# A change to a kernel

A Trainium2 kernel in Tile for eight cores. Each change is traced through the code before it is run; then its result is given, and at the end why.

## The inputs

From the reference program:

~~~python
kernel_name = 'mk_seq_preln_d1_jaxref_r4_29c9e0'
_drawn_inputs = setup_float32
def setup_float32(seed: int=0):
    np.random.seed(seed)
    _w = jnp.asarray
    def _L0_attn_setup():
        import jax, jax.numpy as jnp
        import numpy as np
        NUM_HEADS = 16
        def _l2_normalize_complex(z):
            n = jnp.sqrt(jnp.sum(jnp.abs(z) ** 2, axis=-1, keepdims=True))
            return z / n
        key = jax.random.key(0)
        k1, k2, k3, k4 = jax.random.split(key, 4)
        B, S, D = (4, 1024, 512)
        scale = 1.0 / np.sqrt(D)
        return {'x': jax.random.normal(k1, (B, S, D), dtype=jnp.float32), 'W_q': jax.random.normal(k2, (D, D), dtype=jnp.float32) * scale, 'W_kv': jax.random.normal(k3, (D, D), dtype=jnp.float32) * scale, 'W_o': jax.random.normal(k4, (D, D), dtype=jnp.float32) * scale}
    _L0_attn_in = _L0_attn_setup()
    def _L0_ffn_setup():
        import jax, jax.numpy as jnp
        import numpy as np
        B, S, H, I = (1, 64, 512, 1536)
        def _quantized_matmul(x, w, scale):
            wq = w.astype(jnp.float8_e4m3fn).astype(x.dtype)
            y = jnp.einsum('bsi,io->bso', x, wq)
            return y * scale
        key = jax.random.key(0)
        ks = jax.random.split(key, 7)
        return {'x': jax.random.normal(ks[0], (B, S, H), dtype=jnp.float32), 'gate_w': jax.random.normal(ks[1], (H, I), dtype=jnp.float32) * 0.02, 'up_w': jax.random.normal(ks[2], (H, I), dtype=jnp.float32) * 0.02, 'down_w': jax.random.normal(ks[3], (I, H), dtype=jnp.float32) * 0.02, 'gate_scale': jax.random.uniform(ks[4], (I,), dtype=jnp.float32, minval=0.5, maxval=1.5), 'up_scale': jax.random.uniform(ks[5], (I,), dtype=jnp.float32, minval=0.5, maxval=1.5), 'down_scale': jax.random.uniform(ks[6], (H,), dtype=jnp.float32, minval=0.5, maxval=1.5)}
    _L0_ffn_in = _L0_ffn_setup()
    _d = {'L0_attn_x': _L0_attn_in['x'], 'L0_attn_W_q': _L0_attn_in['W_q'], 'L0_attn_W_kv': _L0_attn_in['W_kv'], 'L0_attn_W_o': _L0_attn_in['W_o'], 'L0_ffn_gate_w': _L0_ffn_in['gate_w'], 'L0_ffn_up_w': _L0_ffn_in['up_w'], 'L0_ffn_down_w': _L0_ffn_in['down_w'], 'L0_ffn_gate_scale': _L0_ffn_in['gate_scale'], 'L0_ffn_up_scale': _L0_ffn_in['up_scale'], 'L0_ffn_down_scale': _L0_ffn_in['down_scale']}
    _x0 = _d['L0_attn_x']
    _d['L0_attn_x'] = jax.random.normal(jax.random.fold_in(jax.random.key(0), 1), (4, 512, 512), dtype=_x0.dtype)
    del _x0
    return _d
def setup_float32(seed=0):
    import zlib
    import numpy as np
    out = dict(_drawn_inputs(seed))
    spreads = {}
    factors = {}
    for name, (base, spread) in spreads.items():
        noise = np.random.default_rng([zlib.crc32(name.encode()), seed]).standard_normal(out[name].shape)
        drawn = base * np.exp(spread * noise) if base else spread * noise
        out[name] = jnp.asarray(drawn.astype(out[name].dtype))
    for name, factor in factors.items():
        out[name] = (out[name] * factor).astype(out[name].dtype)
    return out
def setup_inputs():
    return {k: jnp.asarray(v).astype(jnp.bfloat16) for k, v in setup_float32(0).items()}
~~~

## The kernel

This version passes the check below.

~~~python
import numpy as np
from concourse import mybir
from concourse.libnrt import (
    PhysicalAddress,
    get_dma_mask_from_physical,
    logical_to_physical_core_id,
)
BF = mybir.dt.bfloat16
F32 = mybir.dt.float32
U16 = mybir.dt.uint16
I32 = mybir.dt.int32
ACTF = mybir.ActivationFunctionType
ALU = mybir.AluOpType
AB = ("core_a", "core_b")
ALL = ("core_a", "core_b", "hbm")
def input_shard_spec():
    return {
        "L0_attn_x": (AB, "hbm", None),
        "L0_attn_W_q": ("hbm", AB),
        "L0_attn_W_o": (ALL, None),
        "L0_ffn_gate_w": ("hbm", AB),
        "L0_ffn_up_w": ("hbm", AB),
        "L0_ffn_down_w": (AB, "hbm"),
        "L0_ffn_down_scale": ("hbm",),
        "L0_ffn_up_scale": (AB,),
    }
def _bf16(a):
    import ml_dtypes
    return np.ascontiguousarray(a.astype(ml_dtypes.bfloat16))
def _constants():
    n = np.arange(32)
    re = np.zeros((32, 16))
    im = np.zeros((32, 16))
    g_rr = np.zeros((16, 32))
    g_ii = np.zeros((16, 32))
    g_x = np.zeros((16, 32))
    alt = (-1.0) ** n
    re[:, 0] = 1 / np.sqrt(32)
    im[:, 0] = alt / np.sqrt(32)
    g_rr[0] = 1 / 32
    g_ii[0] = alt / 32
    for j in range(1, 16):
        c = np.cos(2 * np.pi * j * n / 32)
        s = np.sin(2 * np.pi * j * n / 32)
        re[:, j] = np.sqrt(2 / 32) * c
        im[:, j] = -np.sqrt(2 / 32) * s
        g_rr[j] = c / 32
        g_ii[j] = -c / 32
        g_x[j] = -s / 32
    fwd = np.zeros((128, 128))
    for h in range(4):
        for r, m in enumerate((re, im)):
            fwd[h * 32 : h * 32 + 32, r * 64 + h * 16 : r * 64 + h * 16 + 16] = m
    inv = np.zeros((128, 3, 128))
    for h in range(4):
        for half in range(2):
            r = slice(half * 64 + h * 16, half * 64 + h * 16 + 16)
            for t, g in enumerate((g_rr, g_ii, g_x)):
                inv[r, t, h * 32 : h * 32 + 32] = g
    ones = np.kron(np.eye(8), np.ones((16, 16)))
    return _bf16(np.concatenate([np.eye(128), fwd, ones, inv.reshape(128, 384)], axis=1))
def _phys(arm, rank):
    lg = arm.logical - arm.logical % 8 + rank
    return logical_to_physical_core_id(lg, arm.node_id_4 & 1, trn_type="TRN2")
def _mask(arm, src, dst):
    return get_dma_mask_from_physical(_phys(arm, src), _phys(arm, dst))
def _send(cc, arm, dst, out_ap, in_ap, sem):
    pa = PhysicalAddress.from_phys(_phys(arm, dst), node_id=arm.node_id_4)
    cc.remote_dma(
        out_ap,
        in_ap,
        remote_sem=sem,
        pid=pa.pnc,
        routing_id=pa.rid,
        dma_engine_mask=_mask(arm, arm.logical % 8, dst),
    )
def kernel(tc, ins, outs):
    nc = tc.nc
    x_d, wq_d, wkv_d, wo_d = (ins["L0_attn_" + k] for k in ("x", "W_q", "W_kv", "W_o"))
    gw_d, uw_d, dw_d = (ins["L0_ffn_" + k] for k in ("gate_w", "up_w", "down_w"))
    gs_d, us_d, ds_d = (ins["L0_ffn_" + k] for k in ("gate_scale", "up_scale", "down_scale"))
    out = outs[0]
    const_d = nc.inline_tensor(_constants(), name="const_tab")
    ET = mybir.EngineType
    with (
        tc.sbuf_pool(name="w", bufs=1) as wp,
        tc.sbuf_pool(name="work", bufs=2) as sp,
        tc.psum_pool(name="pt", bufs=2) as pt,
        tc.psum_pool(name="pa", bufs=4) as pa,
        tc.psum_pool(name="po", bufs=1) as po,
        tc.manual_schedule(engines={ET.PE, ET.Activation, ET.DVE, ET.SP, ET.Pool}),
    ):
        qall, oall = (wp.tile([128, 8, 256], BF, name=n) for n in ("qall", "oall"))
        gall = [wp.tile([128, 8, 256], BF, name=f"gall{j}") for j in range(3)]
        uall = [wp.tile([128, 8, 256], BF, name=f"uall{j}") for j in range(3)]
        dall = wp.tile([128, 8, 768], BF, name="dall")
        carry = wp.tile([128, 4], F32, name="carry")
        yall = [wp.tile([128, 8, w], BF, name=f"yall{i}") for i, w in enumerate((512, 256, 256))]
        x_sb = wp.tile([128, 2, 512], BF, name="x_sb")
        const = wp.tile([128, 768], BF, name="const")
        raw = {k: wp.tile([128, 768], BF, name="raw_" + k) for k in "gud"}
        wraw = {"q": wp.tile([128, 2, 128], BF, name="w_q"), "o": wp.tile([64, 512], BF, name="w_o")}
        wkv_sb = wp.tile([128, 4, 512], BF, name="wkv_sb")
        dsc = wp.tile([128, 256], BF, name="dsc")
        scl = wp.tile([12, 128], BF, name="scl")
        ush = wp.tile([128, 3], F32, name="ush")
        ush_raw = wp.tile([128, 3], BF, name="ush_raw")
        ident, fwd, ones = const[:, 0:128], const[:, 128:256], const[:, 256:384]
        inv = const[:, 384:768].rearrange("p (t n) -> p t n", t=3)
        nc.sync.dma_start(out=x_sb[:, 0, :], in_=x_d[0, 0:128, :])
        nc.scalar.dma_start(out=const[:, 0:256], in_=const_d[:, 0:256])
        nc.sync.dma_start(out=x_sb[:, 1, :], in_=x_d[0, 128:256, :])
        nc.gpsimd.dma_start(out=wraw["q"][:], in_=wq_d[:, :].rearrange("(c p) d -> p c d", p=128))
        for q, h in ((nc.scalar, 0), (nc.sync, 1)):
            w = slice(h * 256, h * 256 + 256)
            q.dma_start(out=wkv_sb[:, :, w], in_=wkv_d[:, w].rearrange("(c p) d -> p c d", p=128))
        nc.gpsimd.dma_start(out=wraw["o"][:], in_=wo_d[:, :])
        nc.sync.dma_start(out=const[:, 256:768], in_=const_d[:, 256:768])
        nc.sync.dma_start(out=raw["g"][:].rearrange("p (k i) -> p k i", k=2), in_=gw_d[:, :].rearrange("(k p) i -> p k i", p=128))
        nc.sync.dma_start(out=raw["u"][:].rearrange("p (k i) -> p k i", k=2), in_=uw_d[:, :].rearrange("(k p) i -> p k i", p=128))
        nc.scalar.preload_act_table_set("natural_log_exp_and_others")
        warm = wp.tile([128, 512], BF, name="warm")
        zero = wp.tile([128, 4], F32, name="zero")
        eps = wp.tile([128, 1], F32, name="eps")
        nc.vector.memset(warm[:], 0.0)
        nc.vector.memset(zero[:], 0.0)
        nc.vector.memset(eps[:], 1e-5)
        mhalf = wp.tile([128, 1], F32, name="mhalf")
        nc.vector.memset(mhalf[:], -0.5)
        def warmup(n, pool=po, tag="o1"):
            ps = pool.tile([128, 512], F32, tag=tag, name="warm_ps")
            for k in range(n):
                nc.tensor.matmul(ps[:], lhsT=warm[:, 0:128], rhs=warm[:], start=k == 0, stop=k == n - 1)
        warmup(6)
        cc_cm = tc.collective(
            replica_groups=[list(range(8))],
            shared_outs=[qall[:], oall[:], dall[:], carry[:], *(t[:] for t in (*gall, *uall, *yall))],
            sems=14,
        )
        with cc_cm as cc:
            def gather(dst, src, i):
                inc = cc.remote_dma_broadcast_einops(
                    dst, src, remote_sem=cc.sems[i], repeat="R p f -> S p R f"
                )
                cc.wait_inc(cc.sems[i], inc, acquire=[dst])
            st = wp.tile([128, 2, 6], F32, name="st1")
            mv = wp.tile([128, 2, 2], F32, name="mv1")
            rs = wp.tile([128, 2], F32, name="rs1")
            xn = wp.tile([128, 2, 512], BF, name="xn1")
            xnT = wp.tile([128, 4, 256], BF, name="xnT")
            def stats(i):
                nc.vector.bn_stats(out=st[:, i, :], in_=x_sb[:, i, :])
                nc.vector.bn_aggr(out=mv[:, i, :], in_=st[:, i, :])
                nc.scalar.activation(out=rs[:, i : i + 1], in_=mv[:, i, 1:2], func=ACTF.Ln, bias=eps[:])
                nc.scalar.activation(out=rs[:, i : i + 1], in_=rs[:, i : i + 1], func=ACTF.Exp, scale=-0.5)
            def apply(i):
                nc.vector.tensor_scalar(
                    out=xn[:, i, :], in0=x_sb[:, i, :], scalar1=mv[:, i, 0:1], scalar2=rs[:, i : i + 1],
                    op0=ALU.subtract, op1=ALU.mult,
                )
            def turn(i):
                ps = pt.tile([128, 4, 128], BF, tag="tp", name="tp")
                for k in range(4):
                    nc.tensor.transpose(ps[:, k, :], xn[:, i, k * 128 : (k + 1) * 128], ident)
                return ps
            wsh = {k: wp.tile([128, 256], BF, name="wsh_" + k) for k in wraw}
            def prep(k, tag, evac):
                if k == "o":
                    ps = po.tile([128, 4, 64], BF, tag=tag, name="ps_wo")
                    for m in range(4):
                        nc.tensor.transpose(ps[:, m, :], wraw[k][:, m * 128 : (m + 1) * 128], ident[0:64, 0:64])
                else:
                    ps = po.tile([128, 2, 2, 64], F32, tag=tag, name="ps_w")
                    for c in range(2):
                        nc.tensor.matmul(
                            ps[:, :, c, :],
                            lhsT=wraw[k][:, c, :],
                            rhs=fwd.rearrange("p (r f) -> p r f", r=2),
                            start=True,
                            stop=True,
                        )
                evac(out=wsh[k][:], in_=ps[:].rearrange("p a b -> p (a b)" if k == "o" else "p r c f -> p (r c f)"))
            wkvT = wp.tile([128, 4, 512], BF, name="wkvT")
            def prep_kv(m, evac):
                ps = pa.tile([128, 2, 2, 2, 64], F32, tag="acc", name="ps_w")
                for c in range(4):
                    nc.tensor.matmul(
                        ps[:, c // 2, :, c % 2, :],
                        lhsT=wkv_sb[:, c, m * 128 : (m + 1) * 128],
                        rhs=fwd.rearrange("p (r f) -> p r f", r=2),
                        start=True,
                        stop=True,
                    )
                evac(out=wkvT[:, m, :], in_=ps[:].rearrange("p a b c d -> p (a b c d)"))
            stats(0)
            prep("q", "o0", nc.scalar.copy)
            gather(qall[:], wsh["q"][:], 1)
            nc.gpsimd.dma_start(out=raw["d"][:].rearrange("p (j n) -> p j n", j=3), in_=dw_d[:, :].rearrange("(j p) n -> p j n", p=128))
            nc.gpsimd.dma_start(out=dsc[:], in_=ds_d[:].unsqueeze(0).to_broadcast([128, 256]))
            nc.gpsimd.dma_start(out=scl[:], in_=gs_d[:].rearrange("(c p) -> c p", p=128))
            nc.gpsimd.dma_start(out=ush_raw[:], in_=us_d[:].rearrange("(j p) -> p j", p=128))
            warmup(1)
            nc.vector.bn_stats(out=st[:, 1, :], in_=x_sb[:, 1, :])
            nc.vector.bn_aggr(out=mv[:, 1, :], in_=st[:, 1, :])
            apply(0)
            nc.scalar.activation(out=rs[:, 1:2], in_=mv[:, 1, 1:2], func=ACTF.Ln, bias=eps[:])
            nc.scalar.activation(out=rs[:, 1:2], in_=rs[:, 1:2], func=ACTF.Exp, scale=-0.5)
            prep_kv(0, nc.scalar.copy)
            t0 = turn(0)
            apply(1)
            nc.vector.tensor_copy(out=xnT[:, :, 0:128], in_=t0[:])
            prep_kv(1, nc.scalar.copy)
            t1 = turn(1)
            nc.vector.tensor_copy(out=xnT[:, :, 128:256], in_=t1[:])
            prep_kv(2, nc.scalar.copy)
            prep_kv(3, nc.vector.tensor_copy)
            prep("o", "o0", nc.scalar.copy)
            gather(oall[:], wsh["o"][:], 2)
            qt = {k: [wp.tile([128, 768], BF, name=n + k) for n in ("ex_", "mg_", "t_", "q_")] for k in "gud"}
            dus = wp.tile([128, 768], BF, name="dus")
            def down_scales():
                nc.scalar.copy(out=ush[:], in_=ush_raw[:])
                for j in range(3):
                    nc.scalar.activation(
                        out=dus[:, j * 256 : (j + 1) * 256], in_=dsc[:], func=ACTF.Copy, scale=ush[:, j : j + 1]
                    )
            def quantize(k, step):
                ex, mg, t, q = qt[k]
                eng = nc.vector if k == "g" else nc.gpsimd
                if step == 0:
                    nc.vector.tensor_scalar(
                        out=ex[:].bitcast(U16), in0=raw[k][:].bitcast(U16), scalar1=0x7F80, scalar2=None, op0=ALU.bitwise_and
                    )
                elif step == 1:
                    nc.vector.tensor_scalar(
                        out=mg[:], in0=ex[:], scalar1=2.0**-6, scalar2=24.0, op0=ALU.max, op1=ALU.mult
                    )
                elif step == 2:
                    eng.tensor_tensor(out=t[:], in0=raw[k][:], in1=mg[:], op=ALU.add)
                elif step == 3:
                    o, a, b = q[:], t[:], mg[:]
                    if k != "d":
                        o = o.rearrange("p (j k i) -> p j k i", j=3, k=2)
                        a, b = (v.rearrange("p (k j i) -> p j k i", j=3, k=2) for v in (a, b))
                    eng.tensor_tensor(out=o, in0=a, in1=b, op=ALU.subtract)
                else:
                    eng.tensor_tensor(out=q[:], in0=q[:], in1=dus[:], op=ALU.mult)
            def gather_gu(which, j):
                dst, k, sem = (gall, "g", 4) if which == 0 else (uall, "u", 7)
                gather(dst[j][:], qt[k][3][:, j * 256 : (j + 1) * 256], sem + j)
            def project(kind, g, r, st, banks):
                ps = banks[r][:, g, :] if len(banks) == 2 else banks[2 * g + r][:]
                st[r] = ps
                for k in range(4):
                    f0 = g * 256 + r * 128
                    lhsT = wkvT[:, k, f0 : f0 + 128] if kind == "kv" else qall[:, 2 * k + g, r * 128 : (r + 1) * 128]
                    nc.tensor.matmul(ps, lhsT=lhsT, rhs=xnT[:, k, :], start=k == 0, stop=k == 3)
            def square(st, r):
                st["sq", r] = sp.tile([128, 256], BF, tag=f"sq{r}", name="sq")
                nc.scalar.activation(out=st["sq", r][:], in_=st[r], func=ACTF.Square)
            def norm_sum(st):
                st["pn"] = pn = pt.tile([128, 256], F32, tag="tp", name="pn")
                for r in range(2):
                    nc.tensor.matmul(pn[:], lhsT=ones, rhs=st["sq", r][:], start=r == 0, stop=r == 1)
            def norm_ln(st):
                st["ln"] = sp.tile([128, 256], F32, tag="ln", name="ln")
                nc.scalar.activation(out=st["ln"][:], in_=st["pn"][:], func=ACTF.Ln)
            def norm_exp(st):
                st["rn"] = sp.tile([128, 256], F32, tag="rn", name="rn")
                nc.scalar.activation(out=st["rn"][:], in_=st["ln"][:], func=ACTF.Exp, scale=-0.5)
            ka, kb, qa, qb = {}, {}, {}, {}
            tot = wp.tile([128, 4], F32, name="tot")
            kn = [wp.tile([128, 2, 256], BF, name=f"kn{g}") for g in range(2)]
            cs = {(g, i): wp.tile([128, 2, 128], BF, name=f"cs{g}{i}") for g in range(2) for i in range(2)}
            qn = [wp.tile([128, 2, 256], BF, name=f"qn{g}") for g in range(2)]
            def keys(g, kv):
                for r in range(2):
                    nc.vector.scalar_tensor_tensor(
                        out=kn[g][:, r, :], in0=kv[r], scalar=1.0, in1=kv["rn"][:],
                        op0=ALU.mult, op1=ALU.mult, accum_out=tot[:, 2 * g + r : 2 * g + r + 1],
                    )
            def queries(g, qp):
                for r in range(2):
                    nc.vector.tensor_tensor(out=qn[g][:, r, :], in0=qp[r], in1=qp["rn"][:], op=ALU.mult)
            def scan(g, i, parts=(0, 1)):
                for r in parts:
                    n = kn[g][:, r, i * 128 : (i + 1) * 128]
                    nc.vector.tensor_tensor_scan(
                        out=cs[g, i][:, r, :], data0=n, data1=n,
                        initial=cs[g, 0][:, r, 127:128] if i else 0.0, op0=ALU.add, op1=ALU.bypass,
                    )
            quantize("u", 0)
            quantize("u", 1)
            kbanks = [pa.tile([128, 2, 256], F32, tag="acc", name="ps_k") for _ in range(2)]
            qbanks = [pa.tile([128, 256], F32, tag="acc", name="ps_q") for _ in range(2)]
            qbanks += [po.tile([128, 256], F32, tag=f"o{r}", name="ps_q") for r in range(2)]
            project("kv", 0, 0, ka, kbanks)
            square(ka, 0)
            project("kv", 0, 1, ka, kbanks)
            square(ka, 1)
            project("kv", 1, 0, kb, kbanks)
            square(kb, 0)
            norm_sum(ka)
            norm_ln(ka)
            project("kv", 1, 1, kb, kbanks)
            square(kb, 1)
            norm_exp(ka)
            project("q", 0, 0, qa, qbanks)
            norm_sum(kb)
            square(qa, 0)
            norm_ln(kb)
            norm_exp(kb)
            project("q", 0, 1, qa, qbanks)
            square(qa, 1)
            project("q", 1, 0, qb, qbanks)
            square(qb, 0)
            norm_sum(qa)
            norm_ln(qa)
            project("q", 1, 1, qb, qbanks)
            square(qb, 1)
            norm_exp(qa)
            norm_sum(qb)
            norm_ln(qb)
            norm_exp(qb)
            quantize("u", 2)
            quantize("u", 3)
            quantize("g", 0)
            quantize("g", 1)
            quantize("g", 2)
            quantize("g", 3)
            quantize("d", 0)
            quantize("d", 1)
            keys(0, ka)
            keys(1, kb)
            for arm in tc.SwitchCoreId([ET.Pool]):
                r = arm.logical % 8
                if r % 2 == 0:
                    _send(cc, arm, r + 1, carry[:], tot[:], cc.sems[3])
                    _send(cc, arm, r, carry[:], zero[:], cc.sems[3])
                m = _mask(arm, r - r % 2, r)
                cc.wait_inc(cc.sems[3], bin(m).count("1"), acquire=[carry[:]])
            gather_gu(0, 0)
            gather_gu(1, 0)
            gather_gu(0, 1)
            gather_gu(1, 1)
            scan(0, 0)
            scan(1, 0)
            queries(0, qa)
            queries(1, qb)
            quantize("d", 2)
            gather_gu(0, 2)
            gather_gu(1, 2)
            for g in range(2):
                for r in range(2):
                    c, b = cs[g, 0][:, r, :], carry[:, g * 2 + r : g * 2 + r + 1]
                    if g or not r:
                        nc.scalar.activation(out=c, in_=c, func=ACTF.Identity, bias=b)
                    else:
                        nc.vector.tensor_scalar(out=c, in0=c, scalar1=b, scalar2=None, op0=ALU.add)
            pss = pt.tile([128, 12], BF, tag="tp", name="pss")
            nc.tensor.transpose(pss[:], scl[:], ident[0:12, 0:12])
            scT = wp.tile([128, 12], F32, name="scT")
            nc.scalar.copy(out=scT[:], in_=pss[:])
            warmup(5, pa, "acc")
            vT = [wp.tile([128, 2, 2, 128], BF, name=f"vT{i}") for i in range(2)]
            x1 = [wp.tile([128, 512], F32, name=f"x1_{i}") for i in range(2)]
            xn2T = [wp.tile([128, 4, 128], BF, name=f"xn2T{i}") for i in range(2)]
            wos, prods, vps = [[], []], {}, [None, None]
            def products(i, g, eng):
                tk = slice(i * 128, (i + 1) * 128)
                c = cs[g, i]
                pr = sp.tile([128, 2, 2, 128], BF, tag=f"pr{g}", name="pr")
                for a in range(2):
                    eng.tensor_tensor(
                        out=pr[:, a, :, :], in0=c[:], in1=qn[g][:, a, tk].unsqueeze(1).to_broadcast([128, 2, 128]),
                        op=ALU.mult,
                    )
                prods[i, g] = pr
            def inverse(i, g):
                if g == 0:
                    vps[i] = [pa.tile([128, 2, 128], F32, tag="acc", name="ps_v") for _ in range(2)]
                pr = prods[i, g]
                for n, (a, b, t) in enumerate(((0, 0, 0), (1, 1, 1), (0, 1, 2), (1, 0, 2))):
                    for h in range(2):
                        rows = slice(h * 64, h * 64 + 64)
                        nc.tensor.matmul(
                            vps[i][h][:, g, :], lhsT=inv[rows, t, :], rhs=pr[rows, a, b, :], start=n == 0, stop=n == 3
                        )
            def evacuate_values(i, engs):
                for h in range(2):
                    engs[h](out=vT[i][:, h, :, :], in_=vps[i][h][:])
            def project_out(i, half, pool, tag):
                w = slice(half * 256, half * 256 + 256)
                ps = pool.tile([128, 256], F32, tag=tag, name="ps_o")
                nc.tensor.matmul(ps[:], lhsT=ident, rhs=x_sb[:, i, w], start=True, stop=False)
                for n, (h, g) in enumerate(((0, 0), (0, 1), (1, 0), (1, 1))):
                    nc.tensor.matmul(
                        ps[:].rearrange("p (r f) -> p r f", r=4),
                        lhsT=vT[i][:, h, g, :],
                        rhs=oall[:].rearrange("p r (m f) -> p r m f", m=4)[:, 4 * half : 4 * half + 4, 2 * g + h, :],
                        start=False,
                        stop=n == 3,
                    )
                wos[i].append(ps)
            def tiny(name, dt=F32):
                return sp.tile([128, 1], dt, tag=name, name=name)
            def stats2(i):
                st, mv = sp.tile([128, 2, 6], F32, tag="st", name="st"), sp.tile([128, 2], F32, tag="mv", name="mv")
                y, nb = tiny("y"), tiny("nb")
                for h in range(2):
                    nc.vector.bn_stats(out=st[:, h, :], in_=wos[i][h][:])
                nc.vector.bn_aggr(out=mv[:], in_=st[:])
                if i == 0:
                    nc.scalar.activation(out=y[:], in_=mv[:, 1:2], func=ACTF.Ln, bias=eps[:])
                    nc.scalar.activation(out=y[:], in_=y[:], func=ACTF.Exp, scale=-0.5)
                else:
                    nc.gpsimd.tensor_tensor(out=y[:], in0=mv[:, 1:2], in1=eps[:], op=ALU.add)
                    nc.gpsimd.tensor_tensor(out=y[:], in0=y[:], in1=mhalf[:], op=ALU.pow)
                return mv, y, nb
            def shift2(mv, y, nb):
                nc.vector.scalar_tensor_tensor(
                    out=nb[:], in0=mv[:, 0:1], scalar=-1.0, in1=y[:], op0=ALU.mult, op1=ALU.mult
                )
            def apply2(i, mv, y, nb):
                xn = sp.tile([128, 512], BF, tag="xn2", name="xn2")
                nc.vector.tensor_scalar(
                    out=xn[:, 0:256], in0=wos[i][0][:], scalar1=mv[:, 0:1], scalar2=y[:], op0=ALU.subtract, op1=ALU.mult
                )
                nc.scalar.activation(out=xn[:, 256:512], in_=wos[i][1][:], func=ACTF.Identity, bias=nb[:], scale=y[:])
                return xn
            def keep_residual(i):
                for h in range(2):
                    nc.vector.tensor_copy(out=x1[i][:, h * 256 : h * 256 + 256], in_=wos[i][h][:])
            def transpose2(i, xn, engs):
                for h in range(2):
                    ps = pt.tile([128, 2, 128], BF, tag="tp", name="tp2")
                    for k in range(2):
                        f0 = (2 * h + k) * 128
                        nc.tensor.transpose(ps[:, k, :], xn[:, f0 : f0 + 128], ident)
                    engs[h](out=xn2T[i][:, 2 * h : 2 * h + 2, :], in_=ps[:])
            fT = [wp.tile([128, 12, 128], BF, name=f"fT{i}") for i in range(2)]
            order = [(ab, j) for j in range(3) for ab in range(4)]
            def gate_up(i, pair, pool=pa, tags=("acc", "acc")):
                banks = []
                for wall, tag in zip((gall, uall), tags):
                    ps = pool.tile([128, 4, 128], F32, tag=tag, name="ps_f")
                    banks.append(ps)
                    for q in range(2):
                        ab, j = order[2 * pair + q]
                        for k in range(4):
                            h, kk = divmod(k, 2)
                            nc.tensor.matmul(
                                ps[:, q, :],
                                lhsT=wall[j][:, 2 * ab + h, kk * 128 : (kk + 1) * 128],
                                rhs=xn2T[i][:, k, :],
                                start=k == 0,
                                stop=k == 3,
                            )
                return banks
            def activate(i, pair, banks):
                sg = sp.tile([128, 2, 128], BF, tag="sg", name="sg", bufs=3)
                for q in range(2):
                    ab, j = order[2 * pair + q]
                    c = 3 * ab + j
                    nc.scalar.activation(out=sg[:, q, :], in_=banks[0][:, q, :], func=ACTF.Silu, scale=scT[:, c : c + 1])
                nc.vector.tensor_tensor(
                    out=fT[i][:, 2 * pair : 2 * pair + 2, :], in0=banks[1][:, 0:2, :], in1=sg[:], op=ALU.mult
                )
            def ffn_in(i, pair):
                activate(i, pair, gate_up(i, pair))
            def down(i, tag, half=None):
                ps = (pt if tag == "tp" else po).tile([128, 512], F32, tag=tag, name="ps_d")
                for n in range(12):
                    ab, j = order[n]
                    if half is None:
                        o, rhs = ps[:].rearrange("p (h n) -> p h n", h=2), dall[:, 2 * ab : 2 * ab + 2, j * 256 : (j + 1) * 256]
                    else:
                        o, rhs = ps[:, 0:256], dall[:, 2 * ab + half, j * 256 : (j + 1) * 256]
                    nc.tensor.matmul(o, lhsT=fT[i][:, n, :], rhs=rhs, start=n == 0, stop=n == 11)
                return ps
            def residual(ps, i, n, c0, width):
                nc.vector.tensor_tensor(
                    out=yall[n][:, 0, :], in0=ps[:, :width], in1=x1[i][:, c0 : c0 + width], op=ALU.add
                )
            def finish(pieces):
                for arm in tc.SwitchCoreId([ET.Pool, ET.SP]):
                    r = arm.logical % 8
                    for i, n, c0, width in pieces:
                        w = slice(c0, c0 + width)
                        sem = cc.sems[11 + n]
                        if r:
                            _send(cc, arm, 0, yall[n][:, r, :], yall[n][:, 0, :], sem)
                        else:
                            inc = sum(bin(_mask(arm, k, 0)).count("1") for k in range(1, 8))
                            cc.wait_inc(sem, inc, acquire=[yall[n][:]])
                            nc.sync.dma_start(
                                out=out[:, :, :].rearrange("b (h i p) f -> p (b h) i f", h=2, i=2)[:, :, i, w],
                                in_=yall[n][:],
                            )
            products(0, 0, nc.vector)
            inverse(0, 0)
            products(0, 1, nc.vector)
            inverse(0, 1)
            scan(0, 1)
            products(1, 0, nc.gpsimd)
            down_scales()
            evacuate_values(0, (nc.scalar.copy, nc.scalar.copy))
            warmup(1, pt, "tp")
            scan(1, 1)
            products(1, 1, nc.vector)
            quantize("d", 3)
            quantize("d", 4)
            gather(dall[:], qt["d"][3][:], 10)
            project_out(0, 0, po, "o0")
            project_out(0, 1, po, "o1")
            warmup(1, pt, "tp")
            inverse(1, 0)
            inverse(1, 1)
            ln0 = stats2(0)
            evacuate_values(1, (nc.scalar.copy, nc.vector.tensor_copy))
            shift2(*ln0)
            xn0 = apply2(0, *ln0)
            project_out(1, 0, pa, "acc")
            transpose2(0, xn0, (nc.vector.tensor_copy, nc.scalar.copy))
            project_out(1, 1, pa, "acc")
            nc.scalar.preload_act_table_set("silu_and_others")
            keep_residual(0)
            p0 = gate_up(0, 0)
            p1 = gate_up(0, 1, pt, ("tp", "tp"))
            ln1 = stats2(1)
            keep_residual(1)
            activate(0, 0, p0)
            shift2(*ln1)
            xn1 = apply2(1, *ln1)
            activate(0, 1, p1)
            p2 = gate_up(0, 2, po, ("o0", "o1"))
            activate(0, 2, p2)
            ffn_in(0, 3)
            transpose2(1, xn1, (nc.scalar.copy, nc.vector.tensor_copy))
            ffn_in(0, 4)
            ffn_in(0, 5)
            ffn_in(1, 0)
            d0 = down(0, "tp")
            ffn_in(1, 1)
            residual(d0, 0, 0, 0, 512)
            finish([(0, 0, 0, 512)])
            for p in range(2, 6):
                ffn_in(1, p)
            residual(down(1, "o0", 0), 1, 1, 0, 256)
            residual(down(1, "o1", 1), 1, 2, 256, 256)
            finish([(1, 1, 0, 256), (1, 2, 256, 256)])
~~~

## The check

Each version is built for the chip and then run in the instruction-level simulator with its race detector on. The run must end, and the outputs must be finite and agree with the reference within bounds. A version can fail by a data race, a semaphore race, a deadlock, NaN or inf, wrong values, a read of memory that it has not written, or a refusal by the build. The simulator fills memory that was never written with NaN and refuses most reads of bytes that still belong to an earlier tile. Tile gives a tile its slot at its first write; tiles of one tag take their slots in the order in which the code first writes them, while other ready work may be reordered; a deadlock over slots is found when the kernel is built.

## Change 1, to the kernel above

~~~diff
--- before.py
+++ after.py
@@ -110,11 +110,9 @@
         nc.sync.dma_start(out=x_sb[:, 0, :], in_=x_d[0, 0:128, :])
         nc.scalar.dma_start(out=const[:, 0:256], in_=const_d[:, 0:256])
         nc.sync.dma_start(out=x_sb[:, 1, :], in_=x_d[0, 128:256, :])
-        nc.gpsimd.dma_start(out=wraw["q"][:], in_=wq_d[:, :].rearrange("(c p) d -> p c d", p=128))
         for q, h in ((nc.scalar, 0), (nc.sync, 1)):
             w = slice(h * 256, h * 256 + 256)
             q.dma_start(out=wkv_sb[:, :, w], in_=wkv_d[:, w].rearrange("(c p) d -> p c d", p=128))
-        nc.gpsimd.dma_start(out=wraw["o"][:], in_=wo_d[:, :])
         nc.sync.dma_start(out=const[:, 256:768], in_=const_d[:, 256:768])
         nc.sync.dma_start(out=raw["g"][:].rearrange("p (k i) -> p k i", k=2), in_=gw_d[:, :].rearrange("(k p) i -> p k i", p=128))
         nc.sync.dma_start(out=raw["u"][:].rearrange("p (k i) -> p k i", k=2), in_=uw_d[:, :].rearrange("(k p) i -> p k i", p=128))
@@ -143,6 +141,8 @@
                     dst, src, remote_sem=cc.sems[i], repeat="R p f -> S p R f"
                 )
                 cc.wait_inc(cc.sems[i], inc, acquire=[dst])
+            nc.gpsimd.dma_start(out=wraw["q"][:], in_=wq_d[:, :].rearrange("(c p) d -> p c d", p=128))
+            nc.gpsimd.dma_start(out=wraw["o"][:], in_=wo_d[:, :])
             st = wp.tile([128, 2, 6], F32, name="st1")
             mv = wp.tile([128, 2, 2], F32, name="mv1")
             rs = wp.tile([128, 2], F32, name="rs1")
@@ -193,12 +193,6 @@
                     )
                 evac(out=wkvT[:, m, :], in_=ps[:].rearrange("p a b c d -> p (a b c d)"))
             stats(0)
-            prep("q", "o0", nc.scalar.copy)
-            gather(qall[:], wsh["q"][:], 1)
-            nc.gpsimd.dma_start(out=raw["d"][:].rearrange("p (j n) -> p j n", j=3), in_=dw_d[:, :].rearrange("(j p) n -> p j n", p=128))
-            nc.gpsimd.dma_start(out=dsc[:], in_=ds_d[:].unsqueeze(0).to_broadcast([128, 256]))
-            nc.gpsimd.dma_start(out=scl[:], in_=gs_d[:].rearrange("(c p) -> c p", p=128))
-            nc.gpsimd.dma_start(out=ush_raw[:], in_=us_d[:].rearrange("(j p) -> p j", p=128))
             warmup(1)
             nc.vector.bn_stats(out=st[:, 1, :], in_=x_sb[:, 1, :])
             nc.vector.bn_aggr(out=mv[:, 1, :], in_=st[:, 1, :])
@@ -206,15 +200,21 @@
             nc.scalar.activation(out=rs[:, 1:2], in_=mv[:, 1, 1:2], func=ACTF.Ln, bias=eps[:])
             nc.scalar.activation(out=rs[:, 1:2], in_=rs[:, 1:2], func=ACTF.Exp, scale=-0.5)
             prep_kv(0, nc.scalar.copy)
+            prep_kv(1, nc.scalar.copy)
             t0 = turn(0)
             apply(1)
             nc.vector.tensor_copy(out=xnT[:, :, 0:128], in_=t0[:])
-            prep_kv(1, nc.scalar.copy)
+            prep("q", "o0", nc.scalar.copy)
+            gather(qall[:], wsh["q"][:], 1)
             t1 = turn(1)
             nc.vector.tensor_copy(out=xnT[:, :, 128:256], in_=t1[:])
             prep_kv(2, nc.scalar.copy)
             prep_kv(3, nc.vector.tensor_copy)
-            prep("o", "o0", nc.scalar.copy)
+            prep("o", "o1", nc.scalar.copy)
+            nc.gpsimd.dma_start(out=raw["d"][:].rearrange("p (j n) -> p j n", j=3), in_=dw_d[:, :].rearrange("(j p) n -> p j n", p=128))
+            nc.gpsimd.dma_start(out=dsc[:], in_=ds_d[:].unsqueeze(0).to_broadcast([128, 256]))
+            nc.gpsimd.dma_start(out=scl[:], in_=gs_d[:].rearrange("(c p) -> c p", p=128))
+            nc.gpsimd.dma_start(out=ush_raw[:], in_=us_d[:].rearrange("(j p) -> p j", p=128))
             gather(oall[:], wsh["o"][:], 2)
             qt = {k: [wp.tile([128, 768], BF, name=n + k) for n in ("ex_", "mg_", "t_", "q_")] for k in "gud"}
             dus = wp.tile([128, 768], BF, name="dus")
@@ -365,7 +365,7 @@
             vT = [wp.tile([128, 2, 2, 128], BF, name=f"vT{i}") for i in range(2)]
             x1 = [wp.tile([128, 512], F32, name=f"x1_{i}") for i in range(2)]
             xn2T = [wp.tile([128, 4, 128], BF, name=f"xn2T{i}") for i in range(2)]
-            wos, prods, vps = [[], []], {}, [None, None]
+            wos, prods, vps = [[], []], {}, {}
             def products(i, g, eng):
                 tk = slice(i * 128, (i + 1) * 128)
                 c = cs[g, i]
@@ -377,26 +377,24 @@
                     )
                 prods[i, g] = pr
             def inverse(i, g):
-                if g == 0:
-                    vps[i] = [pa.tile([128, 2, 128], F32, tag="acc", name="ps_v") for _ in range(2)]
+                vps[i, g] = pa.tile([128, 2, 128], F32, tag="acc", name="ps_v")
                 pr = prods[i, g]
-                for n, (a, b, t) in enumerate(((0, 0, 0), (1, 1, 1), (0, 1, 2), (1, 0, 2))):
-                    for h in range(2):
-                        rows = slice(h * 64, h * 64 + 64)
+                for h in range(2):
+                    rows = slice(h * 64, h * 64 + 64)
+                    for n, (a, b, t) in enumerate(((0, 0, 0), (1, 1, 1), (0, 1, 2), (1, 0, 2))):
                         nc.tensor.matmul(
-                            vps[i][h][:, g, :], lhsT=inv[rows, t, :], rhs=pr[rows, a, b, :], start=n == 0, stop=n == 3
+                            vps[i, g][:, h, :], lhsT=inv[rows, t, :], rhs=pr[rows, a, b, :], start=n == 0, stop=n == 3
                         )
-            def evacuate_values(i, engs):
-                for h in range(2):
-                    engs[h](out=vT[i][:, h, :, :], in_=vps[i][h][:])
+            def evacuate_values(i, g, eng):
+                eng(out=vT[i][:, g, :, :], in_=vps[i, g][:])
             def project_out(i, half, pool, tag):
                 w = slice(half * 256, half * 256 + 256)
                 ps = pool.tile([128, 256], F32, tag=tag, name="ps_o")
                 nc.tensor.matmul(ps[:], lhsT=ident, rhs=x_sb[:, i, w], start=True, stop=False)
-                for n, (h, g) in enumerate(((0, 0), (0, 1), (1, 0), (1, 1))):
+                for n, (g, h) in enumerate(((0, 0), (0, 1), (1, 0), (1, 1))):
                     nc.tensor.matmul(
                         ps[:].rearrange("p (r f) -> p r f", r=4),
-                        lhsT=vT[i][:, h, g, :],
+                        lhsT=vT[i][:, g, h, :],
                         rhs=oall[:].rearrange("p r (m f) -> p r m f", m=4)[:, 4 * half : 4 * half + 4, 2 * g + h, :],
                         start=False,
                         stop=n == 3,
@@ -499,15 +497,14 @@
                             )
             products(0, 0, nc.vector)
             inverse(0, 0)
+            evacuate_values(0, 0, nc.scalar.copy)
             products(0, 1, nc.vector)
             inverse(0, 1)
+            evacuate_values(0, 1, nc.scalar.copy)
+            down_scales()
             scan(0, 1)
             products(1, 0, nc.gpsimd)
-            down_scales()
-            evacuate_values(0, (nc.scalar.copy, nc.scalar.copy))
-            warmup(1, pt, "tp")
             scan(1, 1)
-            products(1, 1, nc.vector)
             quantize("d", 3)
             quantize("d", 4)
             gather(dall[:], qt["d"][3][:], 10)
@@ -515,17 +512,20 @@
             project_out(0, 1, po, "o1")
             warmup(1, pt, "tp")
             inverse(1, 0)
+            warmup(1, pt, "tp")
+            ln0 = stats2(0)
+            evacuate_values(1, 0, nc.scalar.copy)
+            products(1, 1, nc.vector)
             inverse(1, 1)
-            ln0 = stats2(0)
-            evacuate_values(1, (nc.scalar.copy, nc.vector.tensor_copy))
             shift2(*ln0)
             xn0 = apply2(0, *ln0)
+            evacuate_values(1, 1, nc.vector.tensor_copy)
+            transpose2(0, xn0, (nc.vector.tensor_copy, nc.scalar.copy))
+            nc.scalar.preload_act_table_set("silu_and_others")
             project_out(1, 0, pa, "acc")
-            transpose2(0, xn0, (nc.vector.tensor_copy, nc.scalar.copy))
-            project_out(1, 1, pa, "acc")
-            nc.scalar.preload_act_table_set("silu_and_others")
             keep_residual(0)
             p0 = gate_up(0, 0)
+            project_out(1, 1, pa, "acc")
             p1 = gate_up(0, 1, pt, ("tp", "tp"))
             ln1 = stats2(1)
             keep_residual(1)
~~~

### Trace

1. Hunks in order.
- `wraw["q"]` and `wraw["o"]` loads: same queue and shapes, moved inside the collective.
- `prep("q")`, `gather(qall)` and four Pool loads (`raw["d"]`, `dsc`, `scl`, `ush_raw`): moved later. `prep_kv(1)` moves before `turn(0)`. `prep("o")` goes from tag `o0` to `o1`.
- `vps` becomes a dict; `inverse` makes one `acc` tile `[128,2,128]` per `(i,g)`, with `h` as the middle index and the outer loop.
- `evacuate_values` goes per `g`; `vT` is indexed `g,h`; `project_out` iterates `g,h`.
- Tail: evacuations split, `products(1,1)` later, one `tp` warmup moved, `project_out(1,1)` after `gate_up(0,0)`.

2. Moved loads: is anything read before it is written? `wraw["q"]` is first read by `prep("q", "o0", ...)` and `wraw["o"]` by `prep("o", "o1", ...)`; both loads now stand just after `def gather`, earlier in the program. `raw["d"]` is first read in `quantize("d", 0)`, `scl` in the `pss` transpose, `dsc` and `ush_raw` in `down_scales()`. All follow their loads, and the names are unchanged, so Tile has the read-after-write edges.

3. Pool order: `gather(qall...)` needs `wsh["q"]`, from the Scalar copy of `prep("q")`, which needs `wraw["q"]` and `const`. `wraw["q"]` is issued on Pool before that gather. The `raw["d"]` load now follows the `qall` wait, as it did before. No later Pool item feeds an earlier one. `sems[1]` and `sems[2]` keep one gather each, and every core sends before it waits.

4. Tags `o0` and `o1`. On `o1`: `warmup(6)`, `warmup(1)`, `ps_wo`, `qbanks[3]`, `project_out(0,1)`. `ps_wo` is freed by a Scalar copy placed before `project("q",1,1)`. On `o0`: `ps_w` of q, `qbanks[2]`, `project_out(0,0)`. `queries(1, qb)` reads both q banks before the output projections. No cycle arises. `ps_wo` is 4×64 BF, 512 bytes, well within a bank.

5. `acc`, four slots. Order of first writes: four `prep_kv`, k0, k1, q0, q1, warm, v00, v01, v10, v11, po10, gate, up, po11. If the free pool hands them out round: warm s0 (k0 freed by `keys`), v00 s1, v01 s2 (after `queries(0, qa)`), v10 s3, v11 s0 (the warm tile has no reader), po10 s1 (after Scalar's `evacuate_values(0,0)`), gate s2 (after evacuate 0,1), up s3 (after evacuate 1,0), po11 s0 (after Vector's evacuate 1,1). Every freeing instruction is written earlier on its engine. `ffn_in(0,3)` later needs two slots; `activate(0,0)`, written before it, frees those of gate and up.

6. Can the new engine orders lock? Vector: `stats2(0)` waits for `project_out(0,*)`, which PE has before `inverse(1,0)`. Then `products(1,1)` waits only for `scan(1,1)` and `qn`; PE's `inverse(1,1)` waits for it. Scalar: `evacuate_values(1,0)` follows Ln and Exp of `stats2(0)` and waits for `inverse(1,0)`, whose products come from Pool before `gather(dall...)`. `quantize("d",4)` on Pool needs `dus`, made by Scalar after evacuate (0,1), which depends on Vector products and PE. Every wait points back.

7. `tp`: pss, two warmups, two `tp2`, then p1's two banks: the same sequence as before. `transpose2(0)` evacuates with `vector.tensor_copy` and `scalar.copy`, written before `p1`. No lock here.

8. Indices: `vT[i][:, g, :, :]` takes `vps[i, g][:]`, shape `[128,2,128]` on both sides, with middle axis `h`. `project_out` reads `vT[i][:, g, h, :]` against `oall` block `2 * g + h`, the same pairing as before; only the sum order differs. Values agree.

9. Accumulation bits in `inverse`. One tile is 2×128 fp32, 1024 bytes, in one bank. First trip h=0, columns 0..127: n=0 has `start`, n=1, 2 accumulate, n=3 stops. Then h=1, columns 128..255, `start` clears the bank's bits. Does that break h=0? Its group has had its fourth matmul, and bits rather than data are cleared, so the sum survives. The loop swap to `h` outside is what protects this.

10. Which rows of the array do those matmuls use? `rows = slice(h * 64, h * 64 + 64)`: h=0 reads `inv` and `pr` at partitions 0..63, h=1 at 64..127. With K=64 these are two row tiles, at rows 0 and 64. The old code wrote `vps[i][h]`, a separate tile and so a separate bank per `h`; `g` shared a bank, always from one row tile. The new code writes `vps[i, g][:, h, :]`: both row tiles into one bank, all four quadrants.

11. Is there anything between them? For `(0,0)`: matmul 4 (h=0, n=3) writes columns 0..127 from row tile 0; matmul 5 (h=1, n=0) writes columns 128..255 of that bank from row tile 64. No evacuation, tile change or wait lies between; `evacuate_values` follows all eight. On the Trainium skill's page "TensorE: Matmul & The Clock Gate", matmuls at different row groups run concurrently, starting a few ns apart, though in program order. So queue order does not keep matmul 5 out of the bank while matmul 4 writes.

12. Would disjoint columns close it? The Trainium skill's page "PSUM — Partial Sum Buffer" says that different row tiles may not access one bank at the same time, that software must synchronise them, and that two such writes to one bank × quadrant raise a collision on the chip. Different columns of the bank do not help. Tile gives two TensorE instructions queue order only, so it inserts no wait. The same pair recurs at the h boundary in `inverse(0,1)`, `inverse(1,0)` and `inverse(1,1)`.

13. `ps_wo` on `o1` uses K=64 after a K=128 warmup in that bank; both have their operands at partition 0, so it is a lesser concern.

14. Weighing. Slots, loads, indices and accumulation close. What remains is the pair of row tiles sharing a bank, present at the first `inverse(0, 0)` on every schedule. The expected failure is a PSUM bank conflict between unordered TensorE writes, reported as a data race; the residual doubt is whether the detector models row-tile overlap.

Verdict before the run: it fails with a data race (chance of passing: 27 in 100).

### Result

The version failed with a data race.

~~~text
concourse.bass_interp.WorkerRaceCondition: Worker process crashed during simulation: 1 (exit code 1), 2 (exit code 1), 3 (exit code 1), 5 (exit code 1), 6 (exit code 1), 7 (exit code 1), 8 (exit code 1)
Worker 1 raised bass_rust.PsumBankConflict: PSUM bank conflict (core 0): PE WRITE(ps_v_1428) and the earlier PE WRITE(ps_v_1428) both use PSUM bank 5, partitions 0-31, and nothing orders them: the earlier instruction is PE instruction #174 and engine PE is only synchronized with PE instructions through #154. PSUM collision: two Tensor Engine matmuls from different row tiles (stationary operands at SBUF partitions 0 and 64, tiling mode 64x128) write the same PSUM bank quadrant (partitions 0-127 and 0-127) without ordering. The PE array runs different row tiles of one tiling mode concurrently; o [cut]
Prior Instruction I-1432 :  PE Matmult out=[dt.float32@ps_v_1428_set:[[256, 128], [1, 128]]] in=[dt.bfloat16@pr_1425_set+256:[[512, 64], [1, 128]], dt.bfloat16@const_125_set+640:[[768, 64], [1, 128]]] start_tensor_calc=False stop_tensor_calc=True tile_size=(64, 128) tile_position=(0, 0) ldweights=False  layer=timed_kernel
Current Instruction I-1433 :  PE Matmult out=[dt.float32@ps_v_1428_set+128:[[256, 128], [1, 128]]] in=[dt.bfloat16@pr_1425_set+32768:[[512, 64], [1, 128]], dt.bfloat16@const_125_set+49536:[[768, 64], [1, 128]]] start_tensor_calc=True stop_tensor_calc=False tile_size=(64, 128) tile_position=(64, 0) ldweights=False  layer=timed_kernel
Prior Instruction Traceback:
File "kernel.py", line 499, in kernel
inverse(0, 0)
File "kernel.py", line 385, in inverse
nc.tensor.matmul(
~~~

## Why change 1 failed

Another version passed the same check. Against the failing version (the hunks that bear on the fault; 2 others are left out):

~~~diff
--- before.py
+++ after.py
@@ -51,14 +51,14 @@
     for h in range(4):
         for r, m in enumerate((re, im)):
             fwd[h * 32 : h * 32 + 32, r * 64 + h * 16 : r * 64 + h * 16 + 16] = m
-    inv = np.zeros((128, 3, 128))
+    inv = np.zeros((128, 3, 2, 128))
     for h in range(4):
         for half in range(2):
             r = slice(half * 64 + h * 16, half * 64 + h * 16 + 16)
             for t, g in enumerate((g_rr, g_ii, g_x)):
-                inv[r, t, h * 32 : h * 32 + 32] = g
+                inv[r, t, half, h * 32 : h * 32 + 32] = g
     ones = np.kron(np.eye(8), np.ones((16, 16)))
-    return _bf16(np.concatenate([np.eye(128), fwd, ones, inv.reshape(128, 384)], axis=1))
+    return _bf16(np.concatenate([np.eye(128), fwd, ones, inv.reshape(128, 768)], axis=1))
 def _phys(arm, rank):
     lg = arm.logical - arm.logical % 8 + rank
     return logical_to_physical_core_id(lg, arm.node_id_4 & 1, trn_type="TRN2")
@@ -106,14 +106,14 @@
         ush = wp.tile([128, 3], F32, name="ush")
         ush_raw = wp.tile([128, 3], BF, name="ush_raw")
         ident, fwd, ones = const[:, 0:128], const[:, 128:256], const[:, 256:384]
-        inv = const[:, 384:768].rearrange("p (t n) -> p t n", t=3)
+        inv = const[:, 384:1152].rearrange("p (t h n) -> p t h n", t=3, h=2)
         nc.sync.dma_start(out=x_sb[:, 0, :], in_=x_d[0, 0:128, :])
         nc.scalar.dma_start(out=const[:, 0:256], in_=const_d[:, 0:256])
         nc.sync.dma_start(out=x_sb[:, 1, :], in_=x_d[0, 128:256, :])
         for q, h in ((nc.scalar, 0), (nc.sync, 1)):
             w = slice(h * 256, h * 256 + 256)
             q.dma_start(out=wkv_sb[:, :, w], in_=wkv_d[:, w].rearrange("(c p) d -> p c d", p=128))
-        nc.sync.dma_start(out=const[:, 256:768], in_=const_d[:, 256:768])
+        nc.sync.dma_start(out=const[:, 256:384], in_=const_d[:, 256:384])
         nc.sync.dma_start(out=raw["g"][:].rearrange("p (k i) -> p k i", k=2), in_=gw_d[:, :].rearrange("(k p) i -> p k i", p=128))
         nc.sync.dma_start(out=raw["u"][:].rearrange("p (k i) -> p k i", k=2), in_=uw_d[:, :].rearrange("(k p) i -> p k i", p=128))
         nc.scalar.preload_act_table_set("natural_log_exp_and_others")
@@ -380,10 +381,9 @@
                 vps[i, g] = pa.tile([128, 2, 128], F32, tag="acc", name="ps_v")
                 pr = prods[i, g]
                 for h in range(2):
-                    rows = slice(h * 64, h * 64 + 64)
                     for n, (a, b, t) in enumerate(((0, 0, 0), (1, 1, 1), (0, 1, 2), (1, 0, 2))):
                         nc.tensor.matmul(
-                            vps[i, g][:, h, :], lhsT=inv[rows, t, :], rhs=pr[rows, a, b, :], start=n == 0, stop=n == 3
+                            vps[i, g][:, h, :], lhsT=inv[:, t, h, :], rhs=pr[:, a, b, :], start=n == 0, stop=n == 3
                         )
             def evacuate_values(i, g, eng):
                 eng(out=vT[i][:, g, :, :], in_=vps[i, g][:])
~~~

The rule that decides the case is on the Trainium skill's PSUM page and in the message: TensorE writes from different row tiles of one tiling mode may not use the same PSUM bank and quadrant unless software orders them.

The new `inverse` writes `vps[i, g][:, h, :]` with `rows = slice(h * 64, h * 64 + 64)`. Both 64-row halves therefore land in one tile of 1024 bytes, which lies in one bank.

The message names the pair. I-1432 is `h=0, n=3`: `pr` offset 256 is a=1, b=0, and `const` offset 640 = 384 + 2×128 is t=2. It sits at tile position (64-row mode) (0, 0) with stop set. I-1433 is `h=1, n=0`: 49536 = 64×768 + 384, at (64, 0) with start set. Nothing waits between them, and Tile leaves two TensorE instructions in queue order only. Disjoint columns do not help.

In the earlier kernel, `vps[i][h]` gave each half its own tile, hence its own bank.

The repair cures it. `inv` gains a `half` axis with zeros in the other half's rows, and the matmuls read `inv[:, t, h, :]` and `pr[:, a, b, :]`. All are K=128, so there are no row tiles left to overlap, and the zeros add nothing.

The fault would show on a chip: that page records error 1004 for such writes at 4 or more fp32 columns, and here there are 128.

The trace in hindsight. The forecast was right. Steps 10 to 12 decided it, and step 11's "matmul 4" and "matmul 5" are I-1432 and I-1433 exactly.

Step 3 is false where it says the load "follows the `qall` wait" and "every core sends before it waits": `cc.wait_inc` by default executes nothing and holds no engine, so Pool has no wait there; later accesses of `qall` wait for the count. Its conclusion that no later Pool item feeds an earlier one is unaffected. Step 4's lists are incomplete: they leave out the later `o0` and `o1` tiles of `gate_up(0, 2, po, ("o0", "o1"))` and `down(1, ...)`, which the change leaves in the same order.

Step 14's doubt, "whether the detector models row-tile overlap", is settled: it does. Step 13's "lesser concern" stays in the passing version, which keeps `prep("o", "o1", nc.scalar.copy)`; there the warmup is K=128 and the transposes use a single row tile, so the message's rule does not cover it.

To carry over. When a change merges PSUM tiles, check the start partitions of every matmul that writes the merged bank: K=64 operands at partitions 0 and 64 are different row tiles, and neither queue order nor disjoint columns keeps their writes apart.
